# A change to a kernel

A Trainium2 kernel in Tile for eight cores. Each change is traced through the code before it is run; then its result is given, and at the end why.

## The inputs

From the reference program:

~~~python
kernel_name = 'mk_prb_d1_jaxref_r4_cb0548'
~~~

The reference program's inputs, by name, type and shape, before any split over the cores:

~~~text
L0_attn_hidden_states: bfloat16 [2, 4096, 256]
L0_attn_W_in: bfloat16 [256, 1288]
L0_attn_conv_w: bfloat16 [768, 4]
L0_attn_conv_b: bfloat16 [768]
L0_attn_dt_bias: bfloat16 [8]
L0_attn_A_log: bfloat16 [8]
L0_attn_D: bfloat16 [8]
L0_attn_rms_w: bfloat16 [512]
L0_attn_W_out: bfloat16 [512, 256]
L0_attn_ln_g: bfloat16 [256]
L0_attn_ln_b: bfloat16 [256]
L0_ffn_weight: bfloat16 [256, 256]
L0_ffn_aux_weight1: bfloat16 [256, 256]
L0_ffn_aux_weight2: bfloat16 [256, 256]
L0_ffn_bias: bfloat16 [256]
~~~

## The kernel

This version passes the check below.

~~~python
import numpy as np
import concourse.bass as bass
from concourse import mybir
from concourse.replica_groups import get_cc_xor_peer_info
F32 = mybir.dt.float32
BF16 = mybir.dt.bfloat16
ACT = mybir.ActivationFunctionType
ALU = mybir.AluOpType
ET = mybir.EngineType
PSUM = bass.MemoryType.PSUM
P = 128
NC = 8
T = P * NC
DM = 256
NH = 8
EPS = 1e-5
def input_shard_spec():
    return {}
def bc(ap, axis, n):
    return ap.unsqueeze(axis).to_broadcast(
        list(ap.shape[:axis]) + [n] + list(ap.shape[axis:])
    )
def heads(ap):
    return ap.rearrange("p (t q two) -> p t q two", t=4, two=2)
def per_head(ap):
    return ap.rearrange("p (t two) -> p t two", two=2).unsqueeze(2).to_broadcast([ap.shape[0], 4, 64, 2])
def kernel(tc, ins, outs):
    nc = tc.nc
    out = outs[0]
    pfx = "L0_attn_"
    hs = ins[pfx + "hidden_states"][:, :, :].rearrange("b t d -> (b t) d")
    w_in = ins[pfx + "W_in"]
    mask_tab = nc.inline_tensor(
        np.array([0, 1, 1, 1, 0, 1, 1, 1], dtype=np.float32).reshape(8, 1), name="halo_mask"
    )
    ecs_dram = nc.dram_tensor("ecs_dram", [64, P], BF16)
    import contextlib
    with contextlib.ExitStack() as st:
        cp = st.enter_context(tc.sbuf_pool(name="cp", bufs=1))
        wk = st.enter_context(tc.sbuf_pool(name="wk", bufs=2))
        ps_big = st.enter_context(tc.psum_pool(name="ps_big", bufs=3))
        ps_st = st.enter_context(tc.psum_pool(name="ps_st", bufs=2))
        ps_sm = st.enter_context(tc.psum_pool(name="ps_sm", bufs=2))
        ps_ms = st.enter_context(tc.psum_pool(name="ps_ms", bufs=1))
        srecv = cp.tile([P, 3, 528], BF16, name="srecv")
        recv = cp.tile([P, 7, NC, DM], BF16, name="recv")
        nc.vector.memset(srecv[:], 0.0)
        cc = st.enter_context(
            tc.collective(
                replica_groups=[list(range(8))],
                shared_outs=[srecv[:], recv[:]],
                sems=1 + NC,
            )
        )
        pid = nc.sync.partition_id()
        x_sb = cp.tile([P, NC + 1, DM], BF16, name="x_sb")
        xv = hs[bass.ds(pid * T, T), :].rearrange("(c p) d -> p c d", p=P)
        nc.sync.dma_start(out=x_sb[:, 0:4, :], in_=xv[:, 0:4, :])
        nc.sync.dma_start(out=x_sb[:, 4:8, :], in_=xv[:, 4:8, :])
        hp_ = nc.sync.snap((pid * T + (2 * 4096 - 3)) % (2 * 4096))
        nc.sync.dma_start(out=x_sb[0:3, NC, :], in_=hs[bass.ds(hp_, 3), :])
        hmask = cp.tile([P, 1], F32, name="hmask")
        nc.sync.dma_start(out=hmask[0:3, :], in_=mask_tab[bass.ds(pid, 1), :].to_broadcast([3, 1]))
        convw = cp.tile([P, 6, 2, 4], BF16, name="convw")
        cwv = ins[pfx + "conv_w"][:, :].rearrange("(t b c) k -> c t b k", b=2, c=64)
        w_sb = cp.tile([P, 2, 1288], BF16, name="w_sb")
        wv = w_in[:, :].rearrange("(k p) n -> p k n", p=P)
        for sh in range(2):
            nc.scalar.dma_start(out=convw[64 * sh:64 * sh + 64], in_=cwv)
        nc.scalar.dma_start(out=w_sb[:, :, 512:1288], in_=wv[:, :, 512:1288])
        alog = cp.tile([P, NH], BF16, name="alog")
        nc.scalar.dma_start(out=alog[:], in_=ins[pfx + "A_log"][:].unsqueeze(0).to_broadcast([P, NH]))
        dtb = cp.tile([P, NH], BF16, name="dtb")
        nc.scalar.dma_start(out=dtb[:], in_=ins[pfx + "dt_bias"][:].unsqueeze(0).to_broadcast([P, NH]))
        convb = cp.tile([P, 2], BF16, name="convb")
        nc.scalar.dma_start(out=convb[:], in_=ins[pfx + "conv_b"][512:768].rearrange("(t p) -> p t", p=P))
        cbx = cp.tile([P, 512], BF16, name="cbx")
        nc.vector.memset(cbx[:], 0.0)
        nc.sync.dma_start(out=cbx[0:1, :], in_=ins[pfx + "conv_b"][0:512].unsqueeze(0))
        dsb = cp.tile([P, NH], BF16, name="dsb")
        nc.sync.dma_start(out=dsb[:], in_=ins[pfx + "D"][:].unsqueeze(0).to_broadcast([P, NH]))
        nc.sync.dma_start(out=w_sb[:, :, 0:512], in_=wv[:, :, 0:512])
        ffw = cp.tile([P, 3, 2, DM], BF16, name="ffw")
        for i, nm in enumerate(["L0_ffn_weight", "L0_ffn_aux_weight1", "L0_ffn_aux_weight2"]):
            nc.sync.dma_start(out=ffw[:, i], in_=ins[nm][:, :].rearrange("(k p) n -> p k n", p=P))
        wo_sb = cp.tile([P, 4, DM], BF16, name="wo_sb")
        nc.sync.dma_start(out=wo_sb[:], in_=ins[pfx + "W_out"][:, :].rearrange("(k p) n -> p k n", p=P))
        rmsw = cp.tile([P, 4], BF16, name="rmsw")
        nc.sync.dma_start(out=rmsw[:], in_=ins[pfx + "rms_w"][:].rearrange("(t p) -> p t", p=P))
        g_bc = cp.tile([P, DM], BF16, name="g_bc")
        nc.sync.dma_start(out=g_bc[:], in_=ins[pfx + "ln_g"][:].unsqueeze(0).to_broadcast([P, DM]))
        b_bc = cp.tile([P, DM], BF16, name="b_bc")
        nc.sync.dma_start(out=b_bc[:], in_=ins[pfx + "ln_b"][:].unsqueeze(0).to_broadcast([P, DM]))
        fbias = cp.tile([P, DM], BF16, name="fbias")
        nc.vector.memset(fbias[:], 0.0)
        nc.sync.dma_start(out=fbias[0:1, :], in_=ins["L0_ffn_bias"][:].unsqueeze(0))
        ones = cp.tile([P, P], BF16, name="ones")
        nc.vector.memset(ones[:], 1.0)
        ident = cp.tile([P, P], BF16, name="ident")
        nc.gpsimd.affine_select(out=ident[:], in_=ones[:], pattern=[[-1, P]], compare_op=ALU.is_equal,
                                fill=0.0, base=0, channel_multiplier=1)
        triu = cp.tile([P, P], BF16, name="triu")
        nc.gpsimd.affine_select(out=triu[:], in_=ones[:], pattern=[[1, P]], compare_op=ALU.is_ge,
                                fill=0.0, base=0, channel_multiplier=-1)
        slow = cp.tile([P, P], BF16, name="slow")
        nc.gpsimd.affine_select(out=slow[:], in_=ones[:], pattern=[[-1, P]], compare_op=ALU.is_gt,
                                fill=0.0, base=0, channel_multiplier=1)
        e0 = cp.tile([P, P], BF16, name="e0")
        nc.gpsimd.affine_select(out=e0[:], in_=ones[:], pattern=[[0, P]], compare_op=ALU.is_equal,
                                fill=0.0, base=0, channel_multiplier=1)
        inv512 = cp.tile([P, 1], BF16, name="inv512")
        nc.vector.memset(inv512[:], 1.0 / 512.0)
        epsc = cp.tile([P, 1], F32, name="epsc")
        nc.vector.memset(epsc[:], EPS)
        dident = cp.tile([P, NH, P], BF16, name="dident")
        warm = ps_ms.tile([P, 512], F32, name="warm", tag="ms")
        wrhs = cp.tile([P, 512], BF16, name="wrhs")
        nc.vector.memset(wrhs[:], 0.0)
        for i in range(15):
            nc.tensor.matmul(warm[:], lhsT=ones[:], rhs=wrhs[:], start=True, stop=True)
        nc.scalar.preload_act_table_set("natural_log_exp_and_others")
        st.enter_context(tc.manual_schedule(engines={ET.Activation, ET.DVE, ET.PE}))
        st6 = cp.tile([P, NC + 1, 6], F32, name="st6")
        mv = cp.tile([P, NC + 1, 2], F32, name="mv")
        rstd = cp.tile([P, NC + 1], F32, name="rstd")
        nbias = cp.tile([P, NC + 1], F32, name="nbias")
        xn = cp.tile([P, NC + 1, DM], BF16, name="xn")
        xnT = cp.tile([P, 2, T], BF16, name="xnT")
        xnTh = cp.tile([P, 2, 4], BF16, name="xnTh")
        slot = [0, 1, 2, 3, 5, 6, 7, 8, 4]
        def rows(c):
            return slice(0, 3) if c == NC else slice(0, P)
        def ln_norm(eng, c):
            i, r = slot[c], rows(c)
            if eng is nc.scalar:
                eng.activation(xn[:, c, :], x_sb[:, c, :], ACT.Identity, bias=nbias[:, i:i + 1], scale=rstd[:, i:i + 1])
            else:
                eng.tensor_scalar(out=xn[r, c, :], in0=x_sb[r, c, :], scalar1=mv[r, i, 0:1],
                                  scalar2=rstd[r, i:i + 1], op0=ALU.subtract, op1=ALU.mult)
        def ln_bn(c):
            nc.vector.bn_stats(out=st6[rows(c), slot[c], :], in_=x_sb[rows(c), c, :])
        def ln_aggr(c):
            nc.vector.bn_aggr(out=mv[rows(c), slot[c], :], in_=st6[rows(c), slot[c], :])
        def ln_rstd(lo, hi):
            nc.scalar.activation(rstd[:, lo:hi], mv[:, lo:hi, 1], ACT.Ln, bias=epsc[:])
            nc.scalar.activation(rstd[:, lo:hi], rstd[:, lo:hi], ACT.Exp, scale=-0.5)
        def ln_nbias(lo):
            i = slot[lo]
            nc.vector.scalar_tensor_tensor(out=nbias[:, i + 3:i + 4], in0=mv[:, i + 3:i + 4, 0], scalar=-1.0,
                                           in1=rstd[:, i + 3:i + 4], op0=ALU.mult, op1=ALU.mult)
        def xn_tr(hf, k):
            pt = ps_sm.tile([P, 512], BF16, name="pt", tag="sm")
            for j in range(4):
                nc.tensor.transpose(pt[:, j * P:(j + 1) * P], xn[:, hf * 4 + j, k * P:(k + 1) * P], ident[:])
            return pt
        def xn_transpose(hf, between=None):
            for k in range(2):
                if k and between:
                    between()
                pt = ps_sm.tile([P, 512], BF16, name="pt", tag="sm")
                for j in range(4):
                    nc.tensor.transpose(pt[:, j * P:(j + 1) * P], xn[:, hf * 4 + j, k * P:(k + 1) * P], ident[:])
                if k == 0:
                    nc.scalar.copy(xnT[:, k, hf * 512:(hf + 1) * 512], pt[:])
                else:
                    nc.vector.tensor_copy(xnT[:, k, hf * 512:(hf + 1) * 512], pt[:])
        def keep_warm(n, dst=warm):
            for _ in range(n):
                nc.tensor.matmul(dst[:], lhsT=ones[:], rhs=wrhs[:], start=True, stop=True)
        nc.vector.memset(mv[:, 4, :], 1.0)
        aexp = cp.tile([P, NH], F32, name="aexp")
        def ln_pair(c):
            ln_bn(c)
            ln_bn(c + 1)
            ln_aggr(c)
            ln_aggr(c + 1)
            ln_rstd(slot[c], slot[c] + 2)
        ln_pair(0)
        ln_pair(2)
        ln_norm(nc.vector, 0)
        ln_norm(nc.vector, 1)
        ln_nbias(0)
        ln_norm(nc.scalar, 3)
        ln_norm(nc.vector, 2)
        def stats45():
            ln_bn(4)
            ln_bn(5)
            ln_aggr(4)
            ln_aggr(5)
        xn_transpose(0, stats45)
        ln_rstd(slot[4], slot[4] + 2)
        keep_warm(1)
        cdiag = cp.tile([P, 6, 2, 2, 64], BF16, name="cdiag")
        order = [4, 0, 1, 2, 3]
        for ts in (slice(4, 6), slice(0, 2), slice(2, 4)):
            for sh in range(2):
                pr = slice(64 * sh, 64 * sh + 64)
                nc.gpsimd.affine_select(
                    out=cdiag[pr, ts].rearrange("p t b k c -> p (t b k) c"),
                    in_=convw[pr, ts].rearrange("p t b (k two) -> p (t b k) two", two=2)[:, :, sh:sh + 1].to_broadcast([64, 8, 64]),
                    pattern=[[0, 8], [-1, 64]], compare_op=ALU.is_equal, fill=0.0, base=0, channel_multiplier=1)
        pre = cp.tile([P, 6, T + 4], BF16, name="pre")
        act = cp.tile([P, 2, T], BF16, name="act")
        convbf = cp.tile([P, 2], F32, name="convbf")
        nc.vector.tensor_copy(convbf[:], convb[:])
        def pre_mm(hf, t, pool=None):
            pp = (pool or ps_big).tile([P, 512], F32, name="pp", tag="st" if pool else "big")
            for k in range(2):
                nc.tensor.matmul(pp[:], lhsT=w_sb[:, k, 512 + t * P:512 + (t + 1) * P],
                                 rhs=xnT[:, k, hf * 512:(hf + 1) * 512], start=(k == 0), stop=(k == 1))
            return pp
        def pre_evac(hf, t, eng, pp):
            dst = pre[:, t, 4 + hf * 512:4 + (hf + 1) * 512]
            if eng is nc.scalar:
                eng.copy(dst, pp[:])
            else:
                eng.tensor_copy(dst, pp[:])
        def pre_proj(hf, t, eng, pool=None):
            pre_evac(hf, t, eng, pre_mm(hf, t, pool))
        stk = cp.tile([P, 6, 2, T + 4], BF16, name="stk")
        def stack(ts, j0, j1, eng=nc.sync):
            for b in range(2):
                for sh in range(2):
                    eng.dma_start(out=stk[64 * sh:64 * sh + 64, ts, b, j0:j1],
                                  in_=pre[64 * b:64 * b + 64, ts, j0 + sh:j1 + sh])
        def conv(hf, t):
            pc = ps_big.tile([P, 512], F32, name="pc", tag="big")
            for p in range(2):
                for b in range(2):
                    nc.tensor.matmul(pc[64 * b:64 * b + 64, :], lhsT=cdiag[:, t, b, p, :],
                                     rhs=stk[:, t, b, 1 + 2 * p + hf * 512:1 + 2 * p + hf * 512 + 512],
                                     start=(p == 0), stop=(p == 1), skip_group_check=True)
            nc.scalar.activation(act[:, t - 4, hf * 512:(hf + 1) * 512], pc[:], ACT.Silu, bias=convbf[:, t - 4:t - 3])
        ecsb = cp.tile([P, NC, NH, P], BF16, name="ecsb")
        xtok = cp.tile([P, NC, 512], BF16, name="xtok")
        xdt = cp.tile([P, NC, 512], BF16, name="xdt")
        btok = cp.tile([P, NC, P], BF16, name="btok")
        sl = cp.tile([P, NC - 1, 512], BF16, name="sl")
        def b_tok(hf):
            pb = ps_sm.tile([P, 512], BF16, name="pb", tag="sm")
            for j in range(4):
                nc.tensor.transpose(pb[:, j * P:(j + 1) * P], act[:, 0, (hf * 4 + j) * P:(hf * 4 + j + 1) * P], ident[:])
            nc.scalar.copy(btok[:, hf * 4:hf * 4 + 4, :].rearrange("p c n -> p (c n)"), pb[:])
        def conv_x(c):
            px = ps_big.tile([P, 512], F32, name="px", tag="big")
            nc.tensor.matmul(px[:], lhsT=e0[:], rhs=cbx[:], start=True, stop=False, skip_group_check=True)
            for t in range(4):
                for b in range(2):
                    for p in range(2):
                        nc.tensor.matmul(px[:, t * P + 64 * b:t * P + 64 * b + 64],
                                         lhsT=stk[:, t, b, 1 + 2 * p + c * P:1 + 2 * p + (c + 1) * P],
                                         rhs=cdiag[:, t, b, p, :], start=False, stop=(p == 1), skip_group_check=True)
            nc.scalar.activation(xtok[:, c, :].rearrange("p (t q two) -> p t two q", t=4, two=2),
                                 px[:].rearrange("p (t two q) -> p t two q", t=4, two=2), ACT.Silu)
        xfs = {}
        def x_scale(c):
            xf = xfs[c] = wk.tile([P, 512], BF16, name="xf", bufs=4)
            nc.vector.tensor_tensor(out=heads(xf[:]), in0=heads(xtok[:, c, :]), in1=per_head(fdec[:, c, :]), op=ALU.mult)
            nc.gpsimd.tensor_tensor(out=heads(xdt[:, c, :]), in0=heads(xtok[:, c, :]), in1=per_head(dt[:, c, :]),
                                    op=ALU.mult)
        def state_chunk(c):
            xf = xfs.pop(c)
            pst = ps_st.tile([P, 512], F32, name="pst", tag="st")
            nc.tensor.matmul(pst[:], lhsT=btok[:, c, :], rhs=xf[:], start=True, stop=True)
            if c == 0:
                nc.scalar.copy(sl[:, 0, :], pst[:])
                return
            sn = sl[:, c, :] if c < NC - 1 else ssend[:, 0:512]
            sd = wk.tile([P, 512], BF16, name="sd")
            nc.vector.tensor_tensor(out=heads(sd[:]), in0=heads(sl[:, c - 1, :]), in1=per_head(dec[:, c, :]), op=ALU.mult)
            nc.vector.tensor_tensor(out=sn, in0=sd[:], in1=pst[:], op=ALU.add)
        zs = cp.tile([P, 4, T], BF16, name="zs")
        def z_proj(hf, t):
            pz = ps_sm.tile([P, 512], F32, name="pz", tag="sm")
            for k in range(2):
                nc.tensor.matmul(pz[:], lhsT=w_sb[:, k, t * P:(t + 1) * P], rhs=xnT[:, k, hf * 512:(hf + 1) * 512],
                                 start=(k == 0), stop=(k == 1))
            nc.scalar.activation(zs[:, t, hf * 512:(hf + 1) * 512], pz[:], ACT.Silu)
        fT = cp.tile([P, 2, DM], BF16, name="fT")
        uT = cp.tile([P, 2, DM], BF16, name="uT")
        fw = cp.tile([P, 2, DM], BF16, name="fw")
        def ffn_w(step):
            if step == 0:
                ptw = ps_sm.tile([P, 2, DM], BF16, name="ptw", tag="sm")
                for i in range(2):
                    for j in range(2):
                        nc.tensor.transpose(ptw[:, j, i * P:(i + 1) * P], ffw[:, 0, i, j * P:(j + 1) * P], ident[:])
                nc.scalar.copy(fT[:], ptw[:])
            elif step == 1:
                pu = ps_sm.tile([P, 2, DM], F32, name="pu", tag="sm")
                for e in range(2):
                    for k in range(2):
                        nc.tensor.matmul(pu[:, e, :], lhsT=ffw[:, 1, k, e * P:(e + 1) * P], rhs=fT[:, k, :],
                                         start=(k == 0), stop=(k == 1))
                nc.scalar.copy(uT[:], pu[:])
            else:
                pu2 = ps_sm.tile([P, 2, DM], F32, name="pu2", tag="sm")
                for i in range(2):
                    for k in range(2):
                        nc.tensor.matmul(pu2[:, i, :], lhsT=uT[:, k, i * P:(i + 1) * P], rhs=ffw[:, 2, k, :],
                                         start=(k == 0), stop=(k == 1))
                nc.scalar.copy(fw[:], pu2[:])
        tsum = cp.tile([P, NC, DM], BF16, name="tsum")
        def ffn(c):
            pf = ps_sm.tile([P, 2, DM], F32, name="pf", tag="sm")
            for j in range(2):
                nc.tensor.matmul(pf[:, j, :], lhsT=e0[:], rhs=fbias[:], start=True, stop=False)
                for k in range(2):
                    nc.tensor.matmul(pf[:, j, :], lhsT=xnT[:, k, (c + j) * P:(c + j + 1) * P], rhs=fw[:, k, :],
                                     start=False, stop=(k == 1))
            th = wk.tile([P, 2, DM], BF16, name="th", bufs=4)
            nc.scalar.activation(th[:], pf[:], ACT.Tanh)
            nc.gpsimd.tensor_tensor(out=tsum[:, c:c + 2], in0=tsum[:, c:c + 2], in1=th[:], op=ALU.add)
        gm = cp.tile([P, NC, P], BF16, name="gm")
        cdec = ecsb
        def g_half(hf):
            pg = ps_ms.tile([P, 4, P], F32, name="pg", tag="ms")
            for j in range(4):
                c = hf * 4 + j
                nc.tensor.matmul(pg[:, j, :], lhsT=act[:, 0, c * P:(c + 1) * P], rhs=act[:, 1, c * P:(c + 1) * P],
                                 start=True, stop=True)
            nc.vector.tensor_tensor(out=gm[:, hf * 4:hf * 4 + 4, :], in0=pg[:], in1=bc(triu[:], 1, 4), op=ALU.mult)
        def c_decay(c, eng=nc.vector):
            eng.tensor_tensor(out=cdec[:, c], in0=ecsb[:, c], in1=bc(act[:, 1, c * P:(c + 1) * P], 1, NH),
                                    op=ALU.mult)
        rmsf = cp.tile([P, 4], F32, name="rmsf")
        woc = cp.tile([P, 4, DM], BF16, name="woc")
        wst = cp.tile([P, 4, 6], F32, name="wst")
        wmv = cp.tile([P, 4, 2], F32, name="wmv")
        def wstats():
            nc.vector.tensor_copy(rmsf[:], rmsw[:])
            for t in range(4):
                nc.vector.bn_stats(out=wst[:, t, :], in_=wo_sb[:, t, :])
            for t in range(4):
                nc.vector.bn_aggr(out=wmv[:, t, :], in_=wst[:, t, :])
        def wapply():
            for t in range(4):
                nc.vector.tensor_scalar(out=woc[:, t, :], in0=wo_sb[:, t, :], scalar1=wmv[:, t, 0:1],
                                        scalar2=rmsf[:, t:t + 1], op0=ALU.subtract, op1=ALU.mult)
        A, V = nc.scalar, nc.vector
        pre_proj(0, 0, A)
        ln_pair(6)
        ln_bn(NC)
        ln_aggr(NC)
        ln_rstd(4, 5)
        ln_norm(nc.vector, 4)
        ln_norm(nc.vector, 5)
        ln_nbias(4)
        ln_norm(nc.scalar, 7)
        ln_norm(nc.vector, 6)
        nc.vector.tensor_mul(rstd[0:3, 4:5], rstd[0:3, 4:5], hmask[0:3, :])
        ln_norm(nc.vector, NC)
        pre_proj(0, 1, A)
        p02 = pre_mm(0, 2)
        p03 = pre_mm(0, 3, ps_st)
        p04 = pre_mm(0, 4, ps_st)
        pts = [xn_tr(1, k) for k in range(2)]
        pth = ps_ms.tile([P, 2, 4], BF16, name="pth", tag="ms")
        for k in range(2):
            nc.tensor.transpose(pth[:, k, 0:3], xn[0:3, NC, k * P:(k + 1) * P], ident[0:3, 0:3])
        pre_evac(0, 2, V, p02)
        nc.scalar.copy(xnT[:, 0, 512:1024], pts[0][:])
        nc.vector.tensor_copy(xnTh[:, :, 0:3], pth[:, :, 0:3])
        php = ps_ms.tile([P, 6, 4], F32, name="php", tag="ms")
        for t in range(6):
            for k in range(2):
                nc.tensor.matmul(php[:, t, 0:3], lhsT=w_sb[:, k, 512 + t * P:512 + (t + 1) * P], rhs=xnTh[:, k, 0:3],
                                 start=(k == 0), stop=(k == 1))
        nc.scalar.copy(xnT[:, 1, 512:1024], pts[1][:])
        pre_evac(0, 3, V, p03)
        nc.vector.tensor_copy(pre[:, :, 1:4], php[:, :, 0:3])
        stack(slice(0, 4), 1, 515)
        nc.scalar.activation(aexp[:], alog[:], ACT.Exp)
        dtp = ps_sm.tile([P, NC, NH], F32, name="dtp", tag="sm")
        for c in range(NC):
            for k in range(2):
                nc.tensor.matmul(dtp[:, c, :], lhsT=xnT[:, k, c * P:(c + 1) * P], rhs=w_sb[:, k, 1280:1288],
                                 start=(k == 0), stop=(k == 1))
        dtr = cp.tile([P, NC, NH], F32, name="dtr")
        nc.vector.tensor_tensor(out=dtr[:], in0=dtp[:], in1=bc(dtb[:], 1, NC), op=ALU.add)
        dta = cp.tile([P, NC * NH], F32, name="dta")
        dtf = dtr[:].rearrange("p c h -> p (c h)")
        nc.vector.scalar_tensor_tensor(out=dta[:], in0=dtf, scalar=-1.0, in1=dtf, op0=ALU.mult, op1=ALU.min)
        pre_evac(0, 4, A, p04)
        nc.scalar.activation(dta[:], dta[:], ACT.Exp)
        nc.scalar.activation(dta[:], dta[:], ACT.Ln, bias=1.0)
        p14 = pre_mm(1, 4)
        pre_evac(1, 4, V, p14)
        stack(4, 1, 1027)
        p10 = pre_mm(1, 0)
        p11 = pre_mm(1, 1)
        p12 = pre_mm(1, 2, ps_st)
        pre_evac(1, 0, A, p10)
        p13 = pre_mm(1, 3, ps_st)
        dt = cp.tile([P, NC, NH], BF16, name="dt")
        nc.vector.scalar_tensor_tensor(out=dta[:], in0=dtf, scalar=0.0, in1=dta[:], op0=ALU.max, op1=ALU.add)
        dA = cp.tile([P, NC, NH], BF16, name="dA")
        nc.vector.scalar_tensor_tensor(out=dA[:], in0=dta[:].rearrange("p (c h) -> p c h", h=NH), scalar=-1.0,
                                       in1=bc(aexp[:], 1, NC), op0=ALU.mult, op1=ALU.mult)
        dAf = dA[:].rearrange("p c h -> p (c h)")
        cums = ps_sm.tile([P, 5, 64], F32, name="cums", tag="sm")
        nc.tensor.matmul(cums[:, 0, :], lhsT=slow[:], rhs=dAf, start=True, stop=True)
        nc.tensor.matmul(cums[:, 1, :], lhsT=ones[:], rhs=dAf, start=True, stop=True)
        for c in range(NC):
            nc.tensor.matmul(cums[:, 2, c * NH:64], lhsT=ones[:], rhs=bc(dA[:, c, :], 1, NC - c), start=(c == 0),
                             stop=(c == NC - 1), skip_group_check=True)
        nc.tensor.matmul(cums[0:64, 3:5, :], lhsT=dAf, rhs=triu[:], start=True, stop=True)
        pre_evac(1, 1, A, p11)
        pre_evac(1, 2, V, p12)
        decs = cp.tile([P, 3, NC, NH], BF16, name="decs")
        nc.scalar.activation(decs[:].rearrange("p a c h -> p (a c h)"), cums[:, 0:3, :].rearrange("p a n -> p (a n)"),
                             ACT.Exp)
        dec, cumd = decs[:, 1], decs[:, 2]
        ecs = cp.tile([64, P], BF16, name="ecs")
        nc.scalar.activation(ecs[:], cums[0:64, 3:5, :].rearrange("p a n -> p (a n)"), ACT.Exp)
        etot = cp.tile([P, NH], F32, name="etot")
        nc.scalar.activation(etot[:], cums[:, 2, 56:64], ACT.Exp)
        nc.vector.tensor_copy(dt[:].rearrange("p c h -> p (c h)"), dta[:])
        fdec = cp.tile([P, NC, NH], BF16, name="fdec")
        nc.vector.tensor_tensor(out=fdec[:].rearrange("p c h -> p (c h)"), in0=decs[:, 0].rearrange("p c h -> p (c h)"),
                                in1=dta[:], op=ALU.mult)
        ssend = cp.tile([P, 528], BF16, name="ssend")
        nc.vector.tensor_copy(ssend[:, 512:528].bitcast(F32), etot[:])
        nc.gpsimd.affine_select(out=dident[:], in_=bc(dsb[:], 2, P), pattern=[[0, NH], [-1, P]],
                                compare_op=ALU.is_equal, fill=0.0, base=0, channel_multiplier=1)
        dAtri = cp.tile([P, NC, NH, P], BF16, name="dAtri")
        def tri(c):
            nc.gpsimd.affine_select(out=dAtri[:, c], in_=bc(dA[:, c, :], 2, P), pattern=[[0, NH], [1, P]],
                                    compare_op=ALU.is_ge, fill=0.0, base=0, channel_multiplier=-1)
        def seg_exp(c, halves=(0, 1)):
            for i in halves:
                seg = ps_big.tile([P, 4, P], F32, name="seg", tag="big")
                nc.tensor.matmul(seg[:], lhsT=slow[:], rhs=dAtri[:, c, 4 * i:4 * i + 4, :], start=True, stop=True)
                nc.scalar.activation(dAtri[:, c, 4 * i:4 * i + 4, :], seg[:], ACT.Exp)
        def ecs_load(c):
            nc.sync.dma_start(out=ecsb[:, c:c + 4].rearrange("p c h l -> p (c h l)"),
                              in_=ecs_dram[c * NH:(c + 4) * NH, :].rearrange("a b -> (a b)").unsqueeze(0)
                              .to_broadcast([P, 4 * NH * P]))
        def tadd(c):
            nc.gpsimd.tensor_tensor(out=tsum[:, c], in0=x_sb[:, c, :], in1=b_bc[:], op=ALU.add)
        tri(0)
        tri(1)
        for c in range(NC):
            tadd(c)
        for c in range(2, NC):
            tri(c)
        nc.scalar.preload_act_table_set("silu_and_others")
        nc.sync.dma_start(out=ecs_dram[:, :], in_=ecs[:])
        pre_evac(1, 3, V, p13)
        stack(slice(0, 4), 515, 1027)
        ffn_w(0)
        pre_proj(0, 5, A)
        pre_proj(1, 5, V)
        stack(5, 1, 1027)
        wstats()
        ecs_load(0)
        ecs_load(4)
        conv_x(0)
        ffn_w(1)
        conv(0, 4)
        conv_x(1)
        x_scale(0)
        wapply()
        conv(1, 4)
        b_tok(0)
        conv_x(2)
        x_scale(1)
        state_chunk(0)
        ffn_w(2)
        conv_x(3)
        x_scale(2)
        state_chunk(1)
        b_tok(1)
        conv_x(4)
        x_scale(3)
        state_chunk(2)
        conv(0, 5)
        conv_x(5)
        x_scale(4)
        state_chunk(3)
        g_half(0)
        conv_x(6)
        x_scale(5)
        state_chunk(4)
        conv(1, 5)
        conv_x(7)
        x_scale(6)
        state_chunk(5)
        z_proj(0, 0)
        x_scale(7)
        state_chunk(6)
        z_proj(0, 1)
        z_proj(0, 2)
        state_chunk(7)
        g_half(1)
        z_proj(0, 3)
        def decay_mul(c):
            nc.vector.tensor_tensor(out=dAtri[:, c], in0=dAtri[:, c], in1=bc(gm[:, c, :], 1, NH), op=ALU.mult)
        for arm in tc.SwitchCoreId([ET.Pool], n=128):
            rank = arm.logical % 8
            q = rank % 4
            for q2 in range(q + 1, 4):
                peer = get_cc_xor_peer_info(arm.logical, q ^ q2, node_id_4=arm.node_id_4)
                cc.remote_dma(srecv[:, q, :], ssend[:], remote_sem=cc.sems[0], pid=peer.peer_pid,
                              routing_id=peer.peer_routing_id, dma_engine_mask=peer.peer_dma_mask)
            inc = 0
            for q2 in range(q):
                peer_l = arm.logical ^ q ^ q2
                inc += bin(get_cc_xor_peer_info(peer_l, q ^ q2, node_id_4=arm.node_id_4).peer_dma_mask).count("1")
            if inc:
                cc.wait_inc(cc.sems[0], inc, acquire=[srecv[:]])
        ffn(0)
        z_proj(1, 0)
        c_decay(0)
        ffn(2)
        z_proj(1, 1)
        c_decay(1)
        ffn(4)
        z_proj(1, 2)
        c_decay(2)
        ffn(6)
        z_proj(1, 3)
        c_decay(7, nc.gpsimd)
        nc.scalar.preload_act_table_set("natural_log_exp_and_others")
        pos = {}
        mss = {}
        hcs = {}
        obuf = cp.tile([P, NC, DM], BF16, name="obuf")
        sI = pre[:].rearrange("p t j -> p (t j)")[:, 0:NC * 512].rearrange("p (c j) -> p c j", c=NC)
        r1 = cp.tile([P, NC], F32, name="r1")
        r2 = cp.tile([P, NC], F32, name="r2")
        ss2 = cp.tile([P, NC], F32, name="ss2")
        def init_state():
            drx = cp.tile([P, 3, NH], BF16, name="drx")
            nc.vector.tensor_copy(drx[:, 1:3], srecv[:, 1:3, 512:528].bitcast(F32))
            s0 = sI[:, 0, :]
            ta = wk.tile([P, 512], BF16, name="ta", bufs=1)
            nc.vector.tensor_tensor(out=heads(ta[:]), in0=heads(srecv[:, 0, 0:512]), in1=per_head(drx[:, 1]), op=ALU.mult)
            nc.vector.tensor_tensor(out=ta[:], in0=ta[:], in1=srecv[:, 1, 0:512], op=ALU.add)
            nc.vector.tensor_tensor(out=heads(ta[:]), in0=heads(ta[:]), in1=per_head(drx[:, 2]), op=ALU.mult)
            nc.vector.tensor_tensor(out=s0, in0=ta[:], in1=srecv[:, 2, 0:512], op=ALU.add)
            for c in range(3, NC):
                carry(nc.gpsimd, c)
        def carry(eng, c):
            eng.tensor_tensor(out=heads(sI[:, c, :]), in0=heads(sI[:, 0, :]), in1=per_head(cumd[:, c - 1]), op=ALU.mult)
            eng.tensor_tensor(out=sI[:, c, :], in0=sI[:, c, :], in1=sl[:, c - 1, :], op=ALU.add)
        pys, yqs = {}, {}
        def y_out(c, h):
            return pys[c][64 * (h % 2):64 * (h % 2) + 64, h // 2, :]
        def y_skip(c):
            pys[c] = ps_st.tile([P, 4, P], F32, name="py", tag="st")
            for h in range(NH):
                nc.tensor.matmul(y_out(c, h), lhsT=heads(xtok[:, c, :])[:, h // 2, :, h % 2], rhs=dident[:, h, :],
                                 start=(h < 2), stop=False, skip_group_check=True)
        def y_local(c):
            for h in range(NH):
                nc.tensor.matmul(y_out(c, h), lhsT=heads(xdt[:, c, :])[:, h // 2, :, h % 2], rhs=dAtri[:, c, h, :],
                                 start=False, stop=True, skip_group_check=True)
        def y_state(c):
            for h in range(NH):
                nc.tensor.matmul(y_out(c, h), lhsT=heads(sI[:, c, :])[:, h // 2, :, h % 2], rhs=cdec[:, c, h, :],
                                 start=False, stop=False, skip_group_check=True)
        def y_gate(c):
            y = wk.tile([P, 4, P], BF16, name="y")
            nc.vector.tensor_tensor(out=y[:], in0=pys.pop(c)[:], in1=zs[:, :, c * P:(c + 1) * P], op=ALU.mult)
            ysq = wk.tile([P, 4, P], BF16, name="ysq")
            if 3 <= c < NC - 1:
                nc.gpsimd.tensor_tensor(out=ysq[:], in0=y[:], in1=y[:], op=ALU.mult)
            else:
                nc.scalar.activation(ysq[:], y[:], ACT.Square)
            yqs[c] = y, ysq
        def out_proj(c):
            y, ysq = yqs.pop(c)
            pt1 = ps_sm.tile([P, 512], F32, name="po1", tag="sm")
            pos[c], mss[c] = po, ms = pt1[:, 0:DM], pt1[:, DM:DM + 1]
            for t in range(4):
                nc.tensor.matmul(po, lhsT=y[:, t, :], rhs=woc[:, t, :], start=(t == 0), stop=(t == 3))
            for t in range(4):
                nc.tensor.matmul(ms, lhsT=ysq[:, t, :], rhs=inv512[:], start=(t == 0), stop=(t == 3))
        def norm_a(c):
            nc.scalar.activation(r1[:, c:c + 1], mss.pop(c), ACT.Ln, bias=epsc[:])
            nc.scalar.activation(r1[:, c:c + 1], r1[:, c:c + 1], ACT.Exp, scale=-0.5)
        def norm_h(c):
            hcs[c] = wk.tile([P, DM], BF16, name="hc", bufs=4)
            nc.vector.scalar_tensor_tensor(out=hcs[c][:], in0=pos.pop(c), scalar=r1[:, c:c + 1],
                                           in1=xn[:, c, :], op0=ALU.mult, op1=ALU.add)
        def norm_b(c):
            hsq = wk.tile([P, DM], BF16, name="hsq", bufs=1)
            nc.scalar.activation(hsq[:], hcs[c][:], ACT.Square, scale=1.0 / 16.0, accum_out=ss2[:, c:c + 1])
            nc.scalar.activation(r2[:, c:c + 1], ss2[:, c:c + 1], ACT.Ln, bias=epsc[:])
            nc.scalar.activation(r2[:, c:c + 1], r2[:, c:c + 1], ACT.Exp, scale=-0.5)
        def norm_c(c):
            uu = wk.tile([P, DM], BF16, name="uu")
            nc.vector.scalar_tensor_tensor(out=uu[:], in0=hcs[c][:], scalar=r2[:, c:c + 1], in1=g_bc[:],
                                           op0=ALU.mult, op1=ALU.mult)
            eng = nc.gpsimd if 1 <= c < 6 else nc.vector
            eng.tensor_tensor(out=obuf[:, c, :], in0=uu[:], in1=tsum[:, c, :], op=ALU.add)
        def send(cs):
            for arm in tc.SwitchCoreId([ET.Pool], n=128):
                rank = arm.logical % 8
                if rank:
                    peer = get_cc_xor_peer_info(arm.logical, rank, node_id_4=arm.node_id_4)
                    for c in cs:
                        cc.remote_dma(recv[:, rank - 1, c, :], obuf[:, c, :], remote_sem=cc.sems[1 + c],
                                      pid=peer.peer_pid, routing_id=peer.peer_routing_id,
                                      dma_engine_mask=peer.peer_dma_mask)
        y_skip(0)
        y_skip(1)
        init_state()
        carry(nc.vector, 1)
        seg_exp(0)
        seg_exp(1, (0,))
        y_state(0)
        y_state(1)
        for c in (3, 4, 6):
            c_decay(c)
        carry(nc.vector, 2)
        decay_mul(0)
        keep_warm(5, ps_ms.tile([P, 512], F32, name="warm2", tag="ms"))
        seg_exp(1, (1,))
        y_local(0)
        y_gate(0)
        seg_exp(2)
        decay_mul(1)
        y_local(1)
        for i in range(NC + 2):
            if 0 <= i - 1 < NC:
                norm_a(i - 1)
            if 0 <= i - 2 < NC:
                norm_b(i - 2)
            if 0 < i < NC - 1:
                y_skip(i + 1)
                y_state(i + 1)
                y_local(i + 1)
            if i < NC:
                out_proj(i)
            if i + 1 < NC:
                y_gate(i + 1)
            if i + 3 < NC:
                seg_exp(i + 3)
            if i + 2 < NC:
                decay_mul(i + 2)
            if i == 0:
                c_decay(5)
            if 0 <= i - 1 < NC:
                norm_h(i - 1)
            if 0 <= i - 2 < NC:
                norm_c(i - 2)
            if 3 <= i < NC + 1:
                send([i - 3])
        send([NC - 2])
        send([NC - 1])
        ov = out[:, :, :].rearrange("b t d -> (b t) d").rearrange("(r c p) d -> p r c d", r=8, p=P)
        for arm in tc.SwitchCoreId([ET.Pool, ET.SP], n=128):
            rank = arm.logical % 8
            base = arm.logical - rank
            if rank == 0:
                inc = sum(
                    bin(get_cc_xor_peer_info(base + r, r, node_id_4=arm.node_id_4).peer_dma_mask).count("1")
                    for r in range(1, 8)
                )
                for c in range(NC):
                    nc.sync.dma_start(out=ov[:, 0, c, :], in_=obuf[:, c, :])
                    cc.wait_inc(cc.sems[1 + c], inc, acquire=[recv[:, :, c, :]])
                    nc.sync.dma_start(out=ov[:, 1:8, c, :], in_=recv[:, :, c, :])
~~~

## The check

Each version is built for the chip and then run in the instruction-level simulator with its race detector on. The run must end, and the outputs must be finite and agree with the reference within bounds. A version can fail by a data race, a semaphore race, a deadlock, NaN or inf, wrong values, a read of memory that it has not written, or a refusal by the build. The simulator fills memory that was never written with NaN and refuses most reads of bytes that still belong to an earlier tile. Tile gives a tile its slot at its first write; tiles of one tag take their slots in the order in which the code first writes them, while other ready work may be reordered; a deadlock over slots is found when the kernel is built.

## Change 1, to the kernel above

~~~diff
--- before.py
+++ after.py
@@ -76,7 +76,8 @@
         nc.scalar.dma_start(out=convb[:], in_=ins[pfx + "conv_b"][512:768].rearrange("(t p) -> p t", p=P))
         cbx = cp.tile([P, 512], BF16, name="cbx")
         nc.vector.memset(cbx[:], 0.0)
-        nc.sync.dma_start(out=cbx[0:1, :], in_=ins[pfx + "conv_b"][0:512].unsqueeze(0))
+        for r in (0, 32):
+            nc.sync.dma_start(out=cbx[r:r + 1, :], in_=ins[pfx + "conv_b"][0:512].unsqueeze(0))
         dsb = cp.tile([P, NH], BF16, name="dsb")
         nc.sync.dma_start(out=dsb[:], in_=ins[pfx + "D"][:].unsqueeze(0).to_broadcast([P, NH]))
         nc.sync.dma_start(out=w_sb[:, :, 0:512], in_=wv[:, :, 0:512])
@@ -93,7 +94,8 @@
         nc.sync.dma_start(out=b_bc[:], in_=ins[pfx + "ln_b"][:].unsqueeze(0).to_broadcast([P, DM]))
         fbias = cp.tile([P, DM], BF16, name="fbias")
         nc.vector.memset(fbias[:], 0.0)
-        nc.sync.dma_start(out=fbias[0:1, :], in_=ins["L0_ffn_bias"][:].unsqueeze(0))
+        for r in (0, 32):
+            nc.sync.dma_start(out=fbias[r:r + 1, :], in_=ins["L0_ffn_bias"][:].unsqueeze(0))
         ones = cp.tile([P, P], BF16, name="ones")
         nc.vector.memset(ones[:], 1.0)
         ident = cp.tile([P, P], BF16, name="ident")
@@ -106,8 +108,9 @@
         nc.gpsimd.affine_select(out=slow[:], in_=ones[:], pattern=[[-1, P]], compare_op=ALU.is_gt,
                                 fill=0.0, base=0, channel_multiplier=1)
         e0 = cp.tile([P, P], BF16, name="e0")
-        nc.gpsimd.affine_select(out=e0[:], in_=ones[:], pattern=[[0, P]], compare_op=ALU.is_equal,
-                                fill=0.0, base=0, channel_multiplier=1)
+        for r in (0, 32):
+            nc.gpsimd.affine_select(out=e0[r:r + 32, :], in_=ones[r:r + 32, :], pattern=[[0, P]],
+                                    compare_op=ALU.is_equal, fill=0.0, base=0, channel_multiplier=1)
         inv512 = cp.tile([P, 1], BF16, name="inv512")
         nc.vector.memset(inv512[:], 1.0 / 512.0)
         epsc = cp.tile([P, 1], F32, name="epsc")
@@ -241,9 +244,16 @@
             for j in range(4):
                 nc.tensor.transpose(pb[:, j * P:(j + 1) * P], act[:, 0, (hf * 4 + j) * P:(hf * 4 + j + 1) * P], ident[:])
             nc.scalar.copy(btok[:, hf * 4:hf * 4 + 4, :].rearrange("p c n -> p (c n)"), pb[:])
+        pxs = {}
+        def conv_bias(c):
+            for i in range(2):
+                px = pxs[c + i] = ps_big.tile([P, 512], F32, name="px", tag="big")
+                r = slice(32 * i, 32 * i + 32)
+                nc.tensor.matmul(px[:], lhsT=e0[r, :], rhs=cbx[r, :], start=True, stop=False, skip_group_check=True)
         def conv_x(c):
-            px = ps_big.tile([P, 512], F32, name="px", tag="big")
-            nc.tensor.matmul(px[:], lhsT=e0[:], rhs=cbx[:], start=True, stop=False, skip_group_check=True)
+            if c % 2 == 0:
+                conv_bias(c)
+            px = pxs.pop(c)
             for t in range(4):
                 for b in range(2):
                     for p in range(2):
@@ -270,8 +280,8 @@
             nc.vector.tensor_tensor(out=heads(sd[:]), in0=heads(sl[:, c - 1, :]), in1=per_head(dec[:, c, :]), op=ALU.mult)
             nc.vector.tensor_tensor(out=sn, in0=sd[:], in1=pst[:], op=ALU.add)
         zs = cp.tile([P, 4, T], BF16, name="zs")
-        def z_proj(hf, t):
-            pz = ps_sm.tile([P, 512], F32, name="pz", tag="sm")
+        def z_proj(hf, t, pool=None):
+            pz = (pool or ps_sm).tile([P, 512], F32, name="pz", tag="big" if pool else "sm")
             for k in range(2):
                 nc.tensor.matmul(pz[:], lhsT=w_sb[:, k, t * P:(t + 1) * P], rhs=xnT[:, k, hf * 512:(hf + 1) * 512],
                                  start=(k == 0), stop=(k == 1))
@@ -301,13 +311,16 @@
                                          start=(k == 0), stop=(k == 1))
                 nc.scalar.copy(fw[:], pu2[:])
         tsum = cp.tile([P, NC, DM], BF16, name="tsum")
-        def ffn(c):
-            pf = ps_sm.tile([P, 2, DM], F32, name="pf", tag="sm")
+        def ffn(c, pool=None):
+            pf = (pool or ps_sm).tile([P, 2, DM], F32, name="pf", tag="big" if pool else "sm")
             for j in range(2):
-                nc.tensor.matmul(pf[:, j, :], lhsT=e0[:], rhs=fbias[:], start=True, stop=False)
+                r = slice(32 * j, 32 * j + 32)
+                nc.tensor.matmul(pf[:, j, :], lhsT=e0[r, :], rhs=fbias[r, :], start=(j == 0), stop=False,
+                                 skip_group_check=True)
+            for j in range(2):
                 for k in range(2):
                     nc.tensor.matmul(pf[:, j, :], lhsT=xnT[:, k, (c + j) * P:(c + j + 1) * P], rhs=fw[:, k, :],
-                                     start=False, stop=(k == 1))
+                                     start=False, stop=(k == 1), skip_group_check=True)
             th = wk.tile([P, 2, DM], BF16, name="th", bufs=4)
             nc.scalar.activation(th[:], pf[:], ACT.Tanh)
             nc.gpsimd.tensor_tensor(out=tsum[:, c:c + 2], in0=tsum[:, c:c + 2], in1=th[:], op=ALU.add)
@@ -427,9 +440,9 @@
         def tri(c):
             nc.gpsimd.affine_select(out=dAtri[:, c], in_=bc(dA[:, c, :], 2, P), pattern=[[0, NH], [1, P]],
                                     compare_op=ALU.is_ge, fill=0.0, base=0, channel_multiplier=-1)
-        def seg_exp(c, halves=(0, 1)):
+        def seg_exp(c, halves=(0, 1), pool=None, tag="big"):
             for i in halves:
-                seg = ps_big.tile([P, 4, P], F32, name="seg", tag="big")
+                seg = (pool or ps_big).tile([P, 4, P], F32, name="seg", tag=tag)
                 nc.tensor.matmul(seg[:], lhsT=slow[:], rhs=dAtri[:, c, 4 * i:4 * i + 4, :], start=True, stop=True)
                 nc.scalar.activation(dAtri[:, c, 4 * i:4 * i + 4, :], seg[:], ACT.Exp)
         def ecs_load(c):
@@ -489,11 +502,11 @@
         z_proj(0, 0)
         x_scale(7)
         state_chunk(6)
-        z_proj(0, 1)
-        z_proj(0, 2)
+        z_proj(0, 1, ps_big)
+        z_proj(0, 2, ps_big)
         state_chunk(7)
         g_half(1)
-        z_proj(0, 3)
+        z_proj(0, 3, ps_big)
         def decay_mul(c):
             nc.vector.tensor_tensor(out=dAtri[:, c], in0=dAtri[:, c], in1=bc(gm[:, c, :], 1, NH), op=ALU.mult)
         for arm in tc.SwitchCoreId([ET.Pool], n=128):
@@ -510,13 +523,13 @@
             if inc:
                 cc.wait_inc(cc.sems[0], inc, acquire=[srecv[:]])
         ffn(0)
-        z_proj(1, 0)
+        z_proj(1, 0, ps_big)
         c_decay(0)
         ffn(2)
         z_proj(1, 1)
         c_decay(1)
         ffn(4)
-        z_proj(1, 2)
+        z_proj(1, 2, ps_big)
         c_decay(2)
         ffn(6)
         z_proj(1, 3)
@@ -527,9 +540,8 @@
         hcs = {}
         obuf = cp.tile([P, NC, DM], BF16, name="obuf")
         sI = pre[:].rearrange("p t j -> p (t j)")[:, 0:NC * 512].rearrange("p (c j) -> p c j", c=NC)
-        r1 = cp.tile([P, NC], F32, name="r1")
-        r2 = cp.tile([P, NC], F32, name="r2")
-        ss2 = cp.tile([P, NC], F32, name="ss2")
+        msq = cp.tile([P, NC + 1, 2], F32, name="msq")
+        rms = cp.tile([P, NC + 1, 2], F32, name="rms")
         def init_state():
             drx = cp.tile([P, 3, NH], BF16, name="drx")
             nc.vector.tensor_copy(drx[:, 1:3], srecv[:, 1:3, 512:528].bitcast(F32))
@@ -577,21 +589,22 @@
                 nc.tensor.matmul(po, lhsT=y[:, t, :], rhs=woc[:, t, :], start=(t == 0), stop=(t == 3))
             for t in range(4):
                 nc.tensor.matmul(ms, lhsT=ysq[:, t, :], rhs=inv512[:], start=(t == 0), stop=(t == 3))
-        def norm_a(c):
-            nc.scalar.activation(r1[:, c:c + 1], mss.pop(c), ACT.Ln, bias=epsc[:])
-            nc.scalar.activation(r1[:, c:c + 1], r1[:, c:c + 1], ACT.Exp, scale=-0.5)
+        def norms(c):
+            lo, hi = (0 if c < NC else 1), (2 if c else 1)
+            if c < NC:
+                nc.vector.tensor_copy(msq[:, c, 0:1], mss.pop(c))
+            if c:
+                hsq = wk.tile([P, DM], BF16, name="hsq", bufs=1)
+                nc.scalar.activation(hsq[:], hcs[c - 1][:], ACT.Square, scale=1.0 / 16.0, accum_out=msq[:, c, 1:2])
+            nc.scalar.activation(rms[:, c, lo:hi], msq[:, c, lo:hi], ACT.Ln, bias=epsc[:])
+            nc.scalar.activation(rms[:, c, lo:hi], rms[:, c, lo:hi], ACT.Exp, scale=-0.5)
         def norm_h(c):
             hcs[c] = wk.tile([P, DM], BF16, name="hc", bufs=4)
-            nc.vector.scalar_tensor_tensor(out=hcs[c][:], in0=pos.pop(c), scalar=r1[:, c:c + 1],
+            nc.vector.scalar_tensor_tensor(out=hcs[c][:], in0=pos.pop(c), scalar=rms[:, c, 0:1],
                                            in1=xn[:, c, :], op0=ALU.mult, op1=ALU.add)
-        def norm_b(c):
-            hsq = wk.tile([P, DM], BF16, name="hsq", bufs=1)
-            nc.scalar.activation(hsq[:], hcs[c][:], ACT.Square, scale=1.0 / 16.0, accum_out=ss2[:, c:c + 1])
-            nc.scalar.activation(r2[:, c:c + 1], ss2[:, c:c + 1], ACT.Ln, bias=epsc[:])
-            nc.scalar.activation(r2[:, c:c + 1], r2[:, c:c + 1], ACT.Exp, scale=-0.5)
         def norm_c(c):
             uu = wk.tile([P, DM], BF16, name="uu")
-            nc.vector.scalar_tensor_tensor(out=uu[:], in0=hcs[c][:], scalar=r2[:, c:c + 1], in1=g_bc[:],
+            nc.vector.scalar_tensor_tensor(out=uu[:], in0=hcs[c][:], scalar=rms[:, c + 1, 1:2], in1=g_bc[:],
                                            op0=ALU.mult, op1=ALU.mult)
             eng = nc.gpsimd if 1 <= c < 6 else nc.vector
             eng.tensor_tensor(out=obuf[:, c, :], in0=uu[:], in1=tsum[:, c, :], op=ALU.add)
@@ -610,24 +623,21 @@
         carry(nc.vector, 1)
         seg_exp(0)
         seg_exp(1, (0,))
+        seg_exp(1, (1,), ps_ms, "ms")
+        seg_exp(2, (0, 1), ps_sm, "sm")
         y_state(0)
         y_state(1)
         for c in (3, 4, 6):
             c_decay(c)
         carry(nc.vector, 2)
         decay_mul(0)
-        keep_warm(5, ps_ms.tile([P, 512], F32, name="warm2", tag="ms"))
-        seg_exp(1, (1,))
         y_local(0)
         y_gate(0)
-        seg_exp(2)
         decay_mul(1)
         y_local(1)
         for i in range(NC + 2):
-            if 0 <= i - 1 < NC:
-                norm_a(i - 1)
-            if 0 <= i - 2 < NC:
-                norm_b(i - 2)
+            if i:
+                norms(i - 1)
             if 0 < i < NC - 1:
                 y_skip(i + 1)
                 y_state(i + 1)
~~~

### Trace

1. The hunks in order.
 - `cbx`: the `conv_b` row goes to partitions 0 and 32 instead of 0 only.
 - `fbias`: likewise for `L0_ffn_bias`.
 - `e0`: two 32-row `affine_select` calls, on partitions 0-31 and 32-63.
 - `conv_bias(c)`: new; allocates two `px` tiles (tag "big", 3 slots) and writes both biases with K=32. `conv_x` calls it on even c.
 - `z_proj`: gains a `pool`; five calls move to `ps_big`.
 - `ffn`: both bias matmuls come first, with K=32 from rows 0-31 and 32-63, `start=(j == 0)`, all into one `pf`.
 - `seg_exp`: gains pool and tag; chunk 1's second half uses "ms", chunk 2 uses "sm"; `warm2` is gone.
 - `r1`, `r2`, `ss2` become `msq`, `rms` of [P, 9, 2]; `norm_a` and `norm_b` merge into `norms`.

2. Bias rows. Is any byte read unwritten? `cbx` and `fbias` are memset whole before the two DMAs, so rows 1-31 and 33-63 hold 0. `e0` is written only on partitions 0-63, but its remaining readers are `e0[r, :]` with r = 0-31 or 32-63. The select's partition index counts from the operand's own start, as the `cdiag` selects need for `sh` = 1 at partitions 64-127. Row 32 of `e0` is therefore ones and rows 33-63 zeros. Each K=32 product gives the bias once. This closes by the ranges.

3. `conv_bias` slots. Can three "big" slots jam? First writes run px0, px1, pc(0,4), pc(1,4), px2, px3, px4, px5, pc(0,5), px6, px7, pc(1,5). For pc(1,4), px0 has been drained by the Silu of `conv_x(0)`. For px2 and px3, px1 and pc(0,4) are drained earlier in program order. At pc(0,5), px4 is drained by its Silu and px5 waits, leaving a free slot. At px6 and px7, px5 and pc(0,5) have had their activations issued earlier. At pc(1,5), px6 is drained. No tile waits for a later reader, and the `z_proj` tiles that follow each have their Silu right behind them.

4. `conv_bias` banks. The two matmuls come from row tiles 0 and 32. Do they write one bank? Each `px` is [P, 512] fp32, 2048 bytes, a whole bank, and `pxs[c]` and `pxs[c + 1]` are live together, so the banks differ. The next matmuls have K=128, use every row group, and follow on the same engine. Each px gets `start=True` once, then accumulates. Closed.

5. `ffn` banks. `pf` is [P, 2, 256] fp32: 2 × 256 × 4 = 2048 bytes, exactly one bank. The first two instructions for c = 0 are:
 - j=0: `lhsT=e0[0:32]`, `rhs=fbias[0:32]`, into `pf[:, 0, :]`, bytes 0-1023 of the bank, partitions 0-127;
 - j=1: `lhsT=e0[32:64]`, `rhs=fbias[32:64]`, into `pf[:, 1, :]`, bytes 1024-2047 of the same bank, partitions 0-127.
 K=32 operands starting at partitions 0 and 32 land in row groups 0 and 1. The Trainium skill's page on TensorE says that matmuls on distinct row groups run concurrently, starting about 4 ns apart, while each streams 256 columns. So the two writes overlap in time.

6. Does anything order them? In the earlier code each bias matmul was K=128 and the K=128 projections stood between the two. Here nothing stands between them, and both are on TensorE, so no semaphore is placed: queue order is all they get. Completion in program order does not keep them apart, since both are writing before either ends. The Trainium skill's PSUM page states that different row tiles may not access one bank at the same time, that software must synchronise them, and that two such writes into one bank × quadrant raise the collision error at four or more fp32 columns. Disjoint columns do not help: the rule goes by bank × quadrant, and all four quadrants are shared. This remains open as a failure, repeated in `ffn(2)`, `ffn(4)` and `ffn(6)`.

7. `ffn` flags. Is the sum itself right? j=0 with `start=True` clears the whole bank's bits; j=1 with `start=False` finds its columns clear and overwrites; the later K=128 matmuls add. In issue order the arithmetic is correct, so the fault is only the overlap.

8. `seg_exp` pools. The "ms" tile needs the slot of `pg` from `g_half(1)`, whose reader, the `gm` multiply, was issued earlier. The two "sm" tiles follow `ffn(6)` and `z_proj(1, 3)`, whose activations are already queued. Each segment's Exp writes `dAtri` before `decay_mul(1)` and `decay_mul(2)` read it. The dropped `warm2` fed no reader.

9. `norms`. Trip i=1: `norms(0)` copies `ms` from PSUM to `msq[:, 0, 0:1]` on VectorE, lo:hi = 0:1, so no unwritten column is read. Trip i=4: `norms(3)` fills column 0 of row 3 from chunk 3 and column 1 from `hcs[2]`, written by `norm_h(2)` in trip 3; then Ln and Exp on both. `norm_h(3)` reads `rms[:, 3, 0:1]`; `norm_c(2)` reads `rms[:, 3, 1:2]`. Trip i=9: `norms(8)` takes 1:2 from `hcs[7]`, and `norm_c(7)` reads `rms[:, 8, 1:2]`, inside the nine rows. The po1 slots are released by `norm_h` and the copy, both ahead of the reuse two chunks later. Operands are legal: one PSUM input per VectorE instruction.

10. Weighing. Slots, values and indices hold, and no build-time cycle appears. The one fault is the pair of bias matmuls in `ffn`: two row tiles, one bank, back to back on every core, with no ordering beyond the queue. It should be met first at `ffn(0)`, as a PSUM bank conflict reported by the race detector. The remaining doubt is whether the check models row-tile overlap.

Verdict before the run: it fails with a data race (chance of passing: 10 in 100).

### Result

The version failed with a data race.

~~~text
concourse.bass_interp.WorkerRaceCondition: Worker process crashed during simulation: 1 (exit code 1), 2 (exit code 1), 3 (exit code 1), 4 (exit code 1), 5 (exit code 1), 6 (exit code 1), 7 (exit code 1), 8 (exit code 1)
Worker 1 raised bass_rust.PsumBankConflict: PSUM bank conflict (core 0): PE WRITE(pf_1051) and the earlier PE WRITE(pf_1051) both use PSUM bank 5, partitions 0-31, and nothing orders them: the earlier instruction is PE instruction #588 and engine PE is only synchronized with PE instructions through #558. PSUM collision: two Tensor Engine matmuls from different row tiles (stationary operands at SBUF partitions 0 and 32, tiling mode 32x128) write the same PSUM bank quadrant (partitions 0-127 and 0-127) without ordering. The PE array runs different row tiles of one tiling mode concurrently; on tr [cut]
Prior Instruction I-1052 :  PE Matmult out=[dt.float32@pf_1051_set:[[512, 128], [1, 256]]] in=[dt.bfloat16@fbias_156_set:[[256, 32], [1, 256]], dt.bfloat16@e0_168_set:[[128, 32], [1, 128]]] start_tensor_calc=True stop_tensor_calc=False tile_size=(32, 128) tile_position=(0, 0) ldweights=False  layer=timed_kernel
Current Instruction I-1053 :  PE Matmult out=[dt.float32@pf_1051_set+256:[[512, 128], [1, 256]]] in=[dt.bfloat16@fbias_156_set+8192:[[256, 32], [1, 256]], dt.bfloat16@e0_168_set+4096:[[128, 32], [1, 128]]] start_tensor_calc=False stop_tensor_calc=False tile_size=(32, 128) tile_position=(32, 0) ldweights=False  layer=timed_kernel
Prior Instruction Traceback:
File "kernel.py", line 525, in kernel
ffn(0)
File "kernel.py", line 318, in ffn
nc.tensor.matmul(pf[:, j, :], lhsT=e0[r, :], rhs=fbias[r, :], start=(j == 0), stop=False,
~~~

## Trying a fix

Steps 5 and 6 found this: I-1052 and I-1053 are the j = 0 and j = 1 bias matmuls of `ffn(0)`, row tiles (0, 0) and (32, 0), writing `pf_1051` in bank 5. Both must use one row tile; `conv_bias` writes separate banks and needs no change.

~~~diff
--- before.py
+++ after.py
@@ -315,5 +315,5 @@
             pf = (pool or ps_sm).tile([P, 2, DM], F32, name="pf", tag="big" if pool else "sm")
             for j in range(2):
-                r = slice(32 * j, 32 * j + 32)
+                r = slice(0, 32)
                 nc.tensor.matmul(pf[:, j, :], lhsT=e0[r, :], rhs=fbias[r, :], start=(j == 0), stop=False,
                                  skip_group_check=True)
~~~

Both K=32 bias matmuls now use partitions 0-31, so one row tile issues them in queue order, and all four `ffn` calls share the line. Row 0 of `e0` and `fbias` still supplies the bias once. The fourth argument, `start`, is untouched, and no tile is added. The remaining risk is a fault hidden behind `ffn(0)`, in the moved `seg_exp` tiles or in `norms`; steps 8 and 9 found those slots and indices sound. Chance of passing: 88 in 100.

The patched version passed the check.

The pass confirms that one row tile for both bias matmuls clears the race, with nothing behind it; the patched version was not run on a chip. The patch cures the fault. It gives up the two bias products' overlap in `ffn` and leaves row 32 of `fbias` without a reader. "Both must use one row tile" is too strict: separate banks would also do, as in `conv_bias`.

## Why change 1 failed

The rule, from the Trainium skill's PSUM page: different row tiles of one tiling mode may not access one bank quadrant at the same time, and software must keep them apart. Before the change each bias matmul had K=128 and took every row group, so no second row tile existed. A chip would be harmed too: the page measured error 1004 at four or more fp32 columns per matmul, and these have 256.

The trace in hindsight. The forecast of a data race was right. Step 6 decided it, with step 5 supplying the row tiles and the shared bank. Step 10's doubt, whether the check "models row-tile overlap", is settled: it does. Steps 3, 8 and 9, on slots and the merged norms, agree with the patched version passing with those lines unchanged.

To carry over. When matmuls use only part of the array's rows and their operands start at different partition offsets, check whether two from different row tiles of one tiling mode, with only queue order between them, write the same PSUM bank quadrant, disjoint columns included; TensorE queue order does not keep them apart.
